# A change to a kernel

A Trainium2 kernel in raw Bass. Each change is traced through the code before it is run; then its result is given, and at the end why.

## The inputs

From the reference program:

~~~python
kernel_name = 'mk_conv_preact_d2_conv_nchw512_r2_f55387'
~~~

The reference program's inputs, by name, type and shape:

~~~text
x: float32 [16, 256, 32, 32]
L0_conv_conv_w: float32 [64, 256, 1, 1]
L0_conv_conv_b: float32 [64]
L0_conv_conv_k_w: float32 [1, 2, 1, 1]
L0_conv_conv_k_b: float32 [1]
L0_conv_conv_k2_w: float32 [1, 2, 1, 1]
L0_conv_conv_k2_b: float32 [1]
L0_conv_conv_kernel_w: float32 [25, 1, 1, 1]
L0_conv_conv_kernel_b: float32 [25]
L0_conv_conv_kernel2_w: float32 [9, 1, 1, 1]
L0_conv_conv_kernel2_b: float32 [9]
L0_conv_adap_bias: float32 [64]
L0_conv_atrous_bias: float32 [64]
L0_conv_fuse_w: float32 [256, 128, 1, 1]
L0_conv_fuse_b: float32 [256]
L1_conv_Wq: float32 [256, 256]
L1_conv_Wkv: float32 [512, 256]
L1_conv_Wout_w: float32 [256, 256]
L1_conv_Wout_b: float32 [256]
L1_conv_rel_h: float32 [31, 16]
L1_conv_rel_w: float32 [31, 16]
~~~

## The kernel

This version passes the check below. Parts that the changes do not touch are left out, as marked.

~~~python
from contextlib import ExitStack
import numpy as np
import concourse.bass as bass
from concourse import mybir
F32 = mybir.dt.float32
BF16 = mybir.dt.bfloat16
ALU = mybir.AluOpType
ACT = mybir.ActivationFunctionType
AX = mybir.AxisListType
N, C, H, W = 16, 256, 32, 32
HW = H * W
HALF = HW // 2
NC2 = C // 128
CM = 64
GROUP = 8
EPS = 1e-5
BATCH = 4
BATCHES = N // BATCH
LO, HI = slice(0, 64), slice(64, 128)
PITCH = W + 2
QUADS = 9
PLANE = QUADS * PITCH
FCH = 4 * PLANE
IMG = CM * FCH + 16
SET = 16 * PLANE
GROUPS = 16
STEP = 7
KROWS = 112
LEAD = 4
RUN = GROUPS * PLANE + 2
COPY = RUN + LEAD
WCOL = 2 * 4 * 2
WIDE = WCOL * 4
WALL = GROUPS * WIDE
PALL = GROUPS * WCOL
WIN = 16
KEYS = WIN * WIN
IN0, IN1 = 8, 24
MORE, LESS = ((0, 0), (0, 1), (2, 1), (3, 1)), ((0, 0), (0, 1), (2, 1))
ACT_UNITS = [MORE, LESS, LESS, MORE]
XS_BEFORE = [0, 8, 14, 20, 28]
CHAINS = [(0, 4), (4, 8), (8, 12), (12, 14), (14, 16)]
WHOLE = 8
COLS = {}
# ... lines 45 to 49 left out
COLUMNS = _at
def build(nc, x, cw_t, columns, wkv, wout_t, out):
    with ExitStack() as ctx:
        def sb(name, shape, dt=F32):
            return ctx.enter_context(nc.sbuf_tensor(name, shape, dt))
        def pb(name, cols):
            return ctx.enter_context(nc.psum_tensor(name, [128, cols], F32))
        def sem(name):
            return ctx.enter_context(nc.semaphore(name))
        fd = nc.dram_tensor("fd", [N * IMG], F32)
        xs = sb("xs", [128, N * NC2 * HW])
        fc = [sb(f"fc{b}", [128, COPY]) for b in range(2)]
        reg = sb("reg", [128, 4096])
        yt = reg[:, 0:1024]
        y2 = [reg[:, 1024:2048], reg[:, 2048:3072]]
        wa = sb("wa", [128, WALL])
        wbuf = [wa[:, :], reg[:, 3072:4096]]
        own = sb("own", [128, 4 * FCH])
        slots = [reg[:, q * FCH:(q + 1) * FCH] for q in range(3)] + \
                [own[:, q * FCH:(q + 1) * FCH] for q in (0, 1, 2, 3, 0)]
        junkt = sb("junkt", [128, 1024])
        wsc = [junkt[:, 512 * b:512 * (b + 1)].rearrange("p (c j m) -> p c j m", c=NC2, j=BATCH) for b in range(2)]
        junk = [junkt[:, 512 * b:512 * (b + 1)].bitcast(BF16) for b in range(2)]
        junkl = [wa[:, 512 * b:512 * (b + 1)].bitcast(BF16) for b in range(2)]
        pre = [sb(f"pre{b}", [128, PALL]) for b in range(2)]
        sv = sb("sv", [128, N * GROUPS * 2])
        at = sb("at", [128, NC2 * C])
        cst = sb("cst", [128, COLUMNS])
        cwt = sb("cw", [128, NC2 * 128])
        cw = cwt[:, :].rearrange("p (c m) -> p c m", c=NC2)
        gmat, fw, fb, wb, cb = (cst[:, COLS[k]] for k in ("gmat", "fw", "fb", "wb", "cb"))
        yb, mixv = cst[:, COLS["yb"]], cst[:, COLS["mix"]]
        sel, mask16 = cst[0:64, COLS["sel"]], cst[0:64, COLS["mask16"]]
        wkc, bkc, onc, mask4 = (cst[0:KROWS, COLS[k]] for k in ("wk", "bk", "on", "mask4"))
        wv, wot = fc[1][:, 0:512], fc[1][:, 512:1024]
        sx = fc[1][0:64, 1024:1536].rearrange("p (n g v) -> p n g v", n=N, v=2)
        sm = sb("sm", [128, 604])
        cut = [0]
        def small(n):
            cut[0] += n
            return sm[:, cut[0] - n:cut[0]]
        mv = small(2 * NC2 * N).rearrange("p (n c s) -> p n c s", n=N, c=NC2)
        gm = small(NC2 * N).rearrange("p (c n) -> p c n", c=NC2)
        bst = small(24 * BATCH).rearrange("p (j c h s) -> p j c h s", j=BATCH, c=NC2, h=2)
        gin = [small(16).rearrange("p (j c s) -> p j c s", j=BATCH, c=NC2) for _ in range(2)]
        gflat = small(16)
        gout = gflat.rearrange("p (j c s) -> p j c s", j=BATCH, c=NC2)
        vareps, rstds = small(8), [small(8) for _ in range(2)]
        gmr = small(8).rearrange("p (c j) -> p c j", c=NC2)
        fbias = small(4)
        gall, gsum, kdom, kab = small(N), small(1), small(2), small(2)
        s12 = small(32).rearrange("p (v n) -> p v n", v=2)
        dk = small(WCOL)[0:KROWS]
        nwb, nwk, nwk4 = small(NC2), small(NC2), small(NC2)
        minus_half = small(NC2 * BATCH)
        epsc = small(1)
        zt = small(16)
        raw = small(NC2 * N)
        accq = small(2 * NC2 * N).rearrange("p (e m) -> p e m", e=2)
        vec = small(4 * NC2 * N).rearrange("p (n c w) -> p n c w", n=N, c=NC2)
        bs = sb("bs", [128, 8 * NC2 * 9])
        l1 = cwt[:, :]
        mean4, l1v, e2, l1r = (l1[:, 8 * k:8 * k + 8] for k in range(4))
        w1 = l1[:, 32:80].rearrange("p (m a b) -> p m a b", a=2, b=3)
        cen = l1[:, 80:112].rearrange("p (m w) -> p m w", w=4)
        gnw = [l1[:, 112 + 32 * b:144 + 32 * b].rearrange("p (c j w) -> p c j w", c=NC2, j=BATCH) for b in range(2)]
        pt = [pb(f"pt{b}", HALF) for b in range(3)]
        pf = [pb(f"pf{c}", HW) for c in range(NC2)]
        px = pb("px", HALF)
        s_const, s_cw = sem("const_loaded"), sem("conv_w_loaded")
        s_x = [sem(f"x_loaded{n}") for n in range(N)]
        s_attw = sem("attention_weights_loaded")
        s_tail = sem("image_tails_zeroed")
        s_fw = [sem(f"f_written{n}") for n in range(N)]
        s_cp = [sem(f"copies_landed{b}") for b in range(2)]
        s_store = sem("stored")
        s_dve, s_pool = sem("dve_step"), sem("pool_step")
        s_zero = sem("pads_zeroed")
        s_fcz = sem("copy_buffers_zeroed")
        s_xs = sem("x_sums_ready")
        s_gin, s_gout = sem("channel_stats_ready"), sem("group_stats_done")
        s_var, s_rstd = sem("variance_ready"), sem("rstd_ready")
        s_gmr, s_gm = sem("shift_ready"), sem("pixel_means_ready")
        s_wsc, s_pbias = sem("scaled_weights_ready"), sem("shift_product_done")
        s_fbias, s_fmm, s_fev = sem("f_bias_ready"), sem("f_products_done"), sem("f_stored")
# ... lines 135 to 139 left out
        s_tap, s_t1, s_y2 = sem("half_tapped"), sem("half_transposed"), sem("y_ready")
# ... lines 141 to 145 left out
        def plane(n, c):
            return xs[:, (n * NC2 + c) * HW:(n * NC2 + c + 1) * HW]
        def image(ap):
            return ap.rearrange("p (r c) -> p r c", c=W)
        def inner_part(engine, n, c):
            img = image(plane(n, c))
            for b in range(2):
                rows = img[:, IN0 + 8 * b:IN0 + 8 * b + 8, IN0:IN1].rearrange("p r (b c) -> p r b c", b=2)
                add = vec[:, n, c, 2 * b:2 * b + 2].unsqueeze(1).unsqueeze(3)
                ins = engine.tensor_tensor(rows, rows, add.to_broadcast([128, 8, 2, 8]), ALU.add)
            return ins
        def wgroup(n, g, r):
            return wbuf[n % 2][0:KROWS, g * WIDE + r * 32:g * WIDE + (r + 1) * 32]
        def wchannel(n, c4):
            return wbuf[n % 2][0:KROWS, :].rearrange("p (k c) -> p k c", c=4)[:, :, c4]
        x_v = x.rearrange("n (c p) h w -> p (n c) (h w)", p=128)
        out_v = out.rearrange("n (c p) h w -> p (n c) (h w)", p=128)
        block = ctx.enter_context(nc.Block())
        @block.sync
        def _(sp):
            for n in range(N):
                sp.dma_start(xs[:, n * NC2 * HW:(n + 1) * NC2 * HW].rearrange("p (c f) -> p c f", c=NC2),
                             x_v[:, n * NC2:(n + 1) * NC2, :]).then_inc(s_x[n], 16)
            sp.wait_ge(s_fcz, 2)
            sp.dma_start(wv.rearrange("p (k c) -> p k c", k=2),
                         wkv[C:2 * C, :].rearrange("(k p) c -> p k c", p=128)).then_inc(s_attw, 16)
            sp.dma_start(wot.rearrange("p (k o) -> p k o", k=2),
                         wout_t.rearrange("(k p) o -> p k o", p=128)).then_inc(s_attw, 16)
            def write_f(n):
                sp.wait_ge(s_fev, n // 2 + 1)
                m = 64 * (n % 2)
                for c4 in range(4):
                    sp.dma_start(bass.AP(fd, n * IMG + c4 * 4 * SET, [[PLANE, GROUPS], [SET, 4], [1, PLANE]]),
                                 slots[n // 2][m + c4:m + c4 + 61:4, :].rearrange("p (h f) -> p h f", h=4)
                                 ).then_inc(s_fw[n], 16)
            def copies(n):
                sp.wait_ge(s_fw[n], 64)
                if n >= 2:
                    sp.wait_ge(s_tap, 2 * (n - 2) + 2)
                for dx in range(5):
                    sp.dma_start(fc[n % 2][dx:dx + 106:STEP, LEAD - dx:LEAD - dx + RUN],
                                 bass.AP(fd, n * IMG, [[SET, 16], [1, RUN]])).then_inc(s_cp[n % 2], 16)
            def store_rows(n, r0, r1):
                src = xs[:, n * NC2 * HW:(n + 1) * NC2 * HW].rearrange("p (c f) -> p c f", c=NC2)
                sp.dma_start(out_v[:, n * NC2:(n + 1) * NC2, r0 * W:r1 * W],
                             src[:, :, r0 * W:r1 * W]).then_inc(s_store, 16)
            def outer(n):
                sp.wait_ge(s_add, 2 * n + 2)
                store_rows(n, 0, IN0)
                store_rows(n, IN1, H)
            def whole(n):
                sp.wait_ge(s_inner, n + 1)
                store_rows(n, 0, H)
            def inner_rows(n):
                sp.wait_ge(s_inner, n + 1)
                store_rows(n, IN0, IN1)
            for n in range(6):
                write_f(n)
            sp.wait_ge(s_tail, 16)
            copies(0)
            write_f(6)
            write_f(7)
            sp.wait_ge(s_smm, 2)
            copies(1)
            write_f(8)
# ... lines 211 to 233 left out
            for n, k in ((15, 2), (14, 3)):
                sp.wait_ge(s_innerd, k)
                if n == 14:
                    sp.wait_ge(s_inner, 15)
                store_rows(n, IN0, IN1)
            sp.wait_ge(s_store, 16 * (10 + 3 * 6))
        @block.gpsimd
        def _(pool):
            steps = [0]
            def link(ins):
                steps[0] += 1
                ins.then_inc(s_pool, 1)
                pool.wait_ge(s_pool, steps[0])
            pool.memset(zt, 0.0)
            pool.memset(minus_half, -0.5)
            pool.memset(epsc, EPS)
            pool.memset(reg[:, :], 0.0).then_inc(s_zero, 1)
            pool.memset(own[:, :], 0.0).then_inc(s_zero, 1)
            def power(k):
                pool.wait_ge(s_var, k + 1)
                pool.tensor_tensor(rstds[k % 2], vareps, minus_half, ALU.pow).then_inc(s_rstd, 1)
            power(0)
            pool.memset(fc[1][:, 1024:COPY], 0.0).then_inc(s_fcz, 1)
            power(1)
            pool.memset(fc[0][:, :], 0.0).then_inc(s_fcz, 1)
            power(2)
            power(3)
            def taps(n):
                if n == 1:
                    pool.wait_ge(s_sv, 1)
                if n == 2:
                    pool.wait_ge(s_sv, 2)
                    pool.wait_ge(s_w0, 2)
                if n >= 3:
                    pool.wait_ge(s_w, n - 2)
                dst = pre[n % 2][0:KROWS, :].rearrange("p (g k v) -> p g k v", g=GROUPS, v=2)
                scale = sv[0:KROWS, n * 32:(n + 1) * 32].rearrange("p (g v) -> p g v", v=2)
                link(pool.tensor_tensor(dst, wkc.rearrange("p (k v) -> p k v", v=2).unsqueeze(1).to_broadcast(
                    [KROWS, GROUPS, 8, 2]), scale.unsqueeze(2).to_broadcast([KROWS, GROUPS, 8, 2]), ALU.mult))
                flat = pre[n % 2][0:KROWS, :].rearrange("p (g k) -> p g k", g=GROUPS)
                pool.tensor_tensor(flat, flat, dk.unsqueeze(1).to_broadcast([KROWS, GROUPS, WCOL]),
                                   ALU.add).then_inc(s_pre, 1)
            def sums(k):
                i0, i1 = CHAINS[k]
                m = NC2 * (i1 - i0)
                cols = slice(NC2 * i0, NC2 * i1)
                pool.wait_ge(s_add, 2 * i1)
                pool.tensor_tensor(accq[:, 0, cols].rearrange("p (n c) -> p n c", c=NC2),
                                   raw[:, cols].rearrange("p (n c) -> p n c", c=NC2),
                                   nwk.unsqueeze(1).to_broadcast([128, i1 - i0, NC2]), ALU.add).then_inc(s_acc, 1)
                pool.wait_ge(s_bs, 2 * i1)
                if k:
# ... lines 286 to 293 left out
            def window_means(k):
# ... lines 295 to 304 left out
                pool.tensor_tensor(gnw[k % 2].rearrange("p c j w -> p j c w")[:, js],
                                   cen[:, 0:m].rearrange("p (j c) w -> p j c w", c=NC2),
                                   l1r[:, 0:m].rearrange("p (j c) -> p j c", c=NC2).unsqueeze(3).to_broadcast(
                                       [128, i1 - i0, NC2, 4]), ALU.mult).then_inc(s_gnw, 1)
            def inner(n):
                for k, (i0, i1) in enumerate(CHAINS):
                    if n == i0:
                        pool.wait_ge(s_vev, k + 1)
                inner_part(pool, n, 0)
                inner_part(pool, n, 1).then_inc(s_inner, 1)
# ... lines 315 to 331 left out
            pool.wait_ge(s_vev, 5)
            inner_part(pool, 14, 1).then_inc(s_inner, 1)
        @block.scalar
        def _(act):
            act.dma_start(cst[:, :], columns).then_inc(s_const, 16)
            act.dma_start(cw, cw_t.rearrange("(c p) m -> p c m", p=128)).then_inc(s_cw, 16)
            act.wait_ge(s_zero, 1)
            act.dma_start(bass.AP(fd, CM * FCH, [[IMG, N], [1, 16]]), zt[0:16, :]).then_inc(s_tail, 16)
            def x_sums(k, u):
                j, c = ACT_UNITS[k][u]
                n = k * BATCH + j
                act.wait_ge(s_x[n], 16)
                if k >= 2 and u == 0:
                    act.wait_ge(s_gout, k - 1)
                for e, (func, scale, dst) in enumerate(((ACT.Copy, 1.0 / HW, mv[:, n, c, 0:1]),
                                                        (ACT.Square, HW ** -0.5, gin[k % 2][:, j, c, 1:2]))):
                    m = XS_BEFORE[k] + 2 * u + e
                    if m >= 2:
                        act.wait_ge(s_xs, m - 1)
                    act.activation(junkl[m % 2], plane(n, c), func, scale=scale, accum_out=dst).then_inc(s_xs, 1)
            def store_f(q):
                k, p = q // 2, q % 2
                act.wait_ge(s_fmm, q + 1)
                act.wait_ge(s_fbias, 2 * (k + 1))
                if q == 0:
                    act.wait_ge(s_zero, 2)
                if q == 7:
                    act.wait_ge(s_fw[6], 64)
                    act.wait_ge(s_fw[7], 64)
                bias = fbias[:, 2 * (k % 2) + p:2 * (k % 2) + p + 1]
                src = pf[p][:, :].rearrange("p (a b c) -> p b a c", b=4, c=W)
                dst = slots[q].rearrange("p (ph k w) -> p ph k w", ph=4, w=PITCH)
                act.activation(dst[:, 2:4, 0:8, 2:PITCH], src[:, 0:2], ACT.Relu, bias=bias)
                act.activation(dst[:, 0:2, 1:9, 2:PITCH], src[:, 2:4], ACT.Relu, bias=bias).then_inc(s_fev, 1)
            def taps(n):
                act.wait_ge(s_pre, n)
                if n == 1:
                    act.wait_ge(s_fw[4], 64)
                    act.wait_ge(s_fw[5], 64)
                if n >= 2:
                    act.wait_ge(s_tap, 2 * (n - 2) + 2)
                for c4 in range(4):
                    ins = act.activation(wchannel(n, c4), pre[n % 2][0:KROWS, :], ACT.Relu, scale=mask4[:, c4:c4 + 1])
                ins.then_inc(s_w, 1)
            def squares(n):
                for c in range(NC2):
                    m = NC2 * n + c
                    act.wait_ge(s_add, m + 1)
                    if m >= 2:
                        act.wait_ge(s_sq, m - 1)
                    act.activation(junk[m % 2], plane(n, c), ACT.Square, bias=nwb[:, c:c + 1],
                                   accum_out=accq[:, 1, m:m + 1]).then_inc(s_sq, 1)
            def group_stats(k):
                m = NC2 * (CHAINS[k][1] - CHAINS[k][0])
                act.wait_ge(s_l1g, k + 1)
                if k:
                    act.wait_ge(s_gnw, k)
                act.activation(mean4[:, 0:m], px[:, 0:m], ACT.Copy, scale=KEYS / HW)
                act.activation(l1v[:, 0:m], px[:, 0:m], ACT.Square, scale=1.0 / HW)
                act.activation(e2[:, 0:m], px[:, 8:8 + m], ACT.Identity, scale=1.0 / HW,
                               bias=epsc).then_inc(s_l1e, 1)
            def inner_vectors(k):
                i0, i1 = CHAINS[k]
                act.wait_ge(s_vec, k + 1)
                src = px[:, 64:96].rearrange("p (c j w) -> p c j w", c=NC2, j=BATCH)[:, :, 0:i1 - i0]
                act.activation(vec[:, i0:i1].rearrange("p n c w -> p c n w"), src, ACT.Copy).then_inc(s_vev, 1)
            for u in range(4):
                x_sums(0, u)
# ... lines 400 to 405 left out
            for u in range(4):
                x_sums(3, u)
            act.wait_ge(s_atm, 1)
            act.activation(at[:, :], pt[1][:, :], ACT.Copy, scale=1.0 / KEYS).then_inc(s_at, 1)
            act.wait_ge(s_p0, 1)
            for c4 in (2, 3):
                ins = act.activation(wchannel(0, c4), pre[0][0:KROWS, :], ACT.Relu, scale=mask4[:, c4:c4 + 1])
            ins.then_inc(s_w0, 1)
            store_f(4)
            taps(1)
            store_f(5)
            store_f(6)
            for n in range(1, N):
# ... lines 419 to 433 left out
        def _(dve):
            steps = [0]
            def link(ins):
                steps[0] += 1
                ins.then_inc(s_dve, 1)
                dve.wait_ge(s_dve, steps[0])
            def x_stats(k, units):
                for j, c in units:
                    n = k * BATCH + j
                    dve.wait_ge(s_x[n], 16)
                    for h in range(2):
                        ins = dve.bn_stats(bst[:, j, c, h, :], plane(n, c)[:, h * HALF:(h + 1) * HALF])
                link(ins)
                for j, c in units:
                    ins = dve.bn_aggr(mv[:, k * BATCH + j, c, :], bst[:, j, c, :, :].rearrange("p h s -> p (h s)"))
                link(ins)
            def group_sums(k):
                m = mv[:, k * BATCH:(k + 1) * BATCH, :, :]
                g = gin[k % 2]
                parts = ((slice(1, 4), 0), (slice(1, 2) if ACT_UNITS[k] is MORE else slice(1, 4, 2), 1))
                for js, c in parts:
                    ins = dve.tensor_tensor(g[:, js, c, 1], m[:, js, c, 0], m[:, js, c, 0], ALU.mult)
                link(ins)
                for js, c in parts:
                    ins = dve.tensor_tensor(g[:, js, c, 1], g[:, js, c, 1], m[:, js, c, 1], ALU.add)
                link(ins)
                dve.wait_ge(s_xs, XS_BEFORE[k + 1])
                dve.tensor_copy(g[:, :, :, 0], m[:, :, :, 0]).then_inc(s_gin, 1)
            def variance(k):
                dve.wait_ge(s_gout, k + 1)
                v = vareps.rearrange("p (j c) -> p j c", c=NC2)
                link(dve.tensor_copy(gflat, px[:, 0:16]))
                link(dve.tensor_tensor(v, gout[:, :, :, 0], gout[:, :, :, 0], ALU.mult))
                link(dve.tensor_tensor(v, gout[:, :, :, 1], v, ALU.subtract))
                dve.tensor_scalar(vareps, vareps, EPS, None, ALU.add).then_inc(s_var, 1)
            def scale(k):
                dve.wait_ge(s_rstd, k + 1)
                r = rstds[k % 2].rearrange("p (j c) -> p j c", c=NC2)
                dve.tensor_tensor(gmr.rearrange("p c j -> p j c"), gout[:, :, :, 0], r, ALU.mult).then_inc(s_gmr, 1)
                g = gm[:, :, k * BATCH:(k + 1) * BATCH]
                m = mv[:, k * BATCH:(k + 1) * BATCH, :, 0].rearrange("p j c -> p c j")
                link(dve.tensor_tensor(g, m, r.rearrange("p j c -> p c j"), ALU.mult))
                dve.wait_ge(s_gmr, k + 1)
                dve.tensor_tensor(g, g, gmr, ALU.subtract).then_inc(s_gm, 1)
            def scaled_weights(k):
                r = rstds[k % 2].rearrange("p (j c) -> p j c", c=NC2)
                if k >= 2:
                    dve.wait_ge(s_fmm, 2 * (k - 1))
                dve.tensor_tensor(wsc[k % 2], cw[:, :, 0:CM].unsqueeze(2).to_broadcast([128, NC2, BATCH, CM]),
                                  r.rearrange("p j c -> p c j").unsqueeze(3).to_broadcast([128, NC2, BATCH, CM]),
                                  ALU.mult).then_inc(s_wsc, 1)
            def f_bias(k):
                dve.wait_ge(s_pbias, k + 1)
                if k >= 2:
                    dve.wait_ge(s_fev, 2 * (k - 1))
                f = fbias[:, 2 * (k % 2):2 * (k % 2) + 2]
                for parts, first in ((LO, 0), (HI, 1)):
                    dve.tensor_scalar(f[parts, :], pt[0][parts, first:4:2], -1.0, cb[parts, :],
                                      ALU.mult, ALU.add).then_inc(s_fbias, 1)
            def constants():
                dve.wait_ge(s_const, 16)
# ... lines 495 to 535 left out
            def masked(n0, n1):
                dve.tensor_tensor(sx[:, n0:n1], mask16.unsqueeze(1).unsqueeze(3).to_broadcast([64, n1 - n0, GROUPS, 2]),
                                  s12[0:64, :, n0:n1].rearrange("p v n -> p n v").unsqueeze(2).to_broadcast(
                                      [64, n1 - n0, GROUPS, 2]), ALU.mult).then_inc(s_sx, 1)
            masked(0, 2)
            masked(2, N)
            dve.wait_ge(s_smm, 1)
            dve.tensor_copy(sv[0:KROWS, 0:64], px[0:KROWS, 0:64]).then_inc(s_sv, 1)
            dve.wait_ge(s_sv, 1)
            dst = pre[0][0:KROWS, :].rearrange("p (g k v) -> p g k v", g=GROUPS, v=2)
            scale0 = sv[0:KROWS, 0:32].rearrange("p (g v) -> p g v", v=2)
            link(dve.tensor_tensor(dst, wkc.rearrange("p (k v) -> p k v", v=2).unsqueeze(1).to_broadcast(
                [KROWS, GROUPS, 8, 2]), scale0.unsqueeze(2).to_broadcast([KROWS, GROUPS, 8, 2]), ALU.mult))
            flat = pre[0][0:KROWS, :].rearrange("p (g k) -> p g k", g=GROUPS)
            dve.tensor_tensor(flat, flat, dk.unsqueeze(1).to_broadcast([KROWS, GROUPS, WCOL]), ALU.add).then_inc(s_p0, 1)
            dve.wait_ge(s_p0, 1)
            for c4 in (0, 1):
                ins = dve.tensor_scalar(wchannel(0, c4), pre[0][0:KROWS, :], mask4[:, c4:c4 + 1], 0.0, ALU.mult, ALU.max)
            ins.then_inc(s_w0, 1)
            dve.wait_ge(s_smm, 2)
            dve.tensor_copy(sv[0:KROWS, 64:512], pt[2][0:KROWS, 64:512]).then_inc(s_sv, 1)
            scaled_weights(3)
            f_bias(3)
            dve.tensor_tensor(fb, pt[0][:, 96:96 + NC2], fb, ALU.add).then_inc(s_fb, 1)
            dve.wait_ge(s_fb, 1)
            def transpose_half(n, h):
                i = 2 * n + h
                dve.wait_ge(s_tap, i + 1)
                if n == 0:
                    dve.wait_ge(s_fw[0], 64)
                    dve.wait_ge(s_fw[1], 64)
                else:
                    dve.wait_ge(s_y2, n)
                dve.transpose(yt[:, h * HALF:(h + 1) * HALF], pt[i % 3][:, :]).then_inc(s_t1, 1)
            def order_image(n):
                dve.wait_ge(s_t1, 2 * n + 2)
                if n < 2:
                    for q in range(2, 6):
                        dve.wait_ge(s_fw[q], 64)
                else:
                    dve.wait_ge(s_fuse, 2 * (n - 2) + 2)
                src = yt.rearrange("p (s q m) -> p q s m", s=4, m=8)
                dve.transpose(y2[n % 2], src).then_inc(s_y2, 1)
            def add(n, c):
                m = NC2 * n + c
                dve.wait_ge(s_fuse, m + 1)
                dve.scalar_tensor_tensor(out=plane(n, c), in0=pf[c][:, :], scalar=fb[:, c:c + 1], in1=plane(n, c),
                                         op0=ALU.add, op1=ALU.add, accum_out=raw[:, m:m + 1]).then_inc(s_add, 1)
            def block_sums(n, c):
                m = NC2 * n + c
                dve.wait_ge(s_add, m + 1)
                src = image(plane(n, c))[:, 4:28, 4:28].rearrange("p (a r) (b c) -> p a b r c", a=3, b=3)
                if n >= 8:
                    dve.wait_ge(s_gnw, 1 if n < 12 else 2)
                dve.reduce_sum(bs[:, 9 * (m % 16):9 * (m % 16) + 9].rearrange("p (a b) -> p a b", a=3), src, AX.XY).then_inc(s_bs, 1)
            for n in range(N):
                transpose_half(n, 0)
# ... lines 593 to 610 left out
        def _(pe):
            pe.wait_ge(s_const, 16)
            pe.wait_ge(s_cw, 16)
            def groups(k):
                pe.wait_ge(s_gin, k + 1)
                pe.matmul(px[:, 0:16], gmat, gin[k % 2].rearrange("p j c s -> p (j c s)"),
                          start=True, stop=True).then_inc(s_gout, 1)
            def shifts(k):
                pe.wait_ge(s_gmr, k + 1)
                for c in range(NC2):
                    mm = pe.matmul(pt[0][:, 0:4], cw[:, c, :], gmr[:, c, :], start=(c == 0), stop=(c == NC2 - 1))
                mm.then_inc(s_pbias, 1)
            def f_pair(q, halves=(0, 1)):
                k, p = q // 2, q % 2
                pe.wait_ge(s_wsc, k + 1)
                if k >= 1:
                    pe.wait_ge(s_fev, q - 1)
                for h in halves:
                    for c in range(NC2):
# ... lines 630 to 633 left out
                if halves[-1]:
                    mm.then_inc(s_fmm, 1)
            for k in range(2):
                groups(k)
# ... lines 638 to 644 left out
            for c in range(NC2):
                for e in range(NC2):
                    mm = pe.matmul(pt[1][:, C * c:C * (c + 1)], wv[:, C * e + 128 * c:C * e + 128 * (c + 1)],
                                   wot[:, C * e:C * (e + 1)], start=(e == 0), stop=(e == NC2 - 1))
            mm.then_inc(s_atm, 1)
            pe.wait_ge(s_gm, BATCHES)
            for c in range(NC2):
                mm = pe.matmul(px[:, 64:64 + N], cw[:, c, :], gm[:, c, :], start=(c == 0), stop=(c == NC2 - 1))
            mm.then_inc(s_gmm, 1)
            f_pair(4, (0,))
            pe.wait_ge(s_fbias, 6)
# ... lines 656 to 658 left out
            flat = fc[1][0:64, 1024:1536]
            pe.matmul(px[0:KROWS, 0:64], sel, flat[:, 0:64], start=True, stop=True).then_inc(s_smm, 1)
            pe.wait_ge(s_sx, 2)
            pe.matmul(pt[2][0:KROWS, 64:512], sel, flat[:, 64:512], start=True, stop=True).then_inc(s_smm, 1)
            shifts(3)
            f_pair(4, (1,))
            def taps(n, h):
                i = 2 * n + h
                if h == 0:
                    pe.wait_ge(s_cp[n % 2], 80 * (n // 2 + 1))
                    if n == 0:
                        pe.wait_ge(s_w0, 2)
                        pe.wait_ge(s_fb, 1)
                    else:
                        pe.wait_ge(s_w, n)
                if i == 1:
                    pe.wait_ge(s_at, 1)
                if i == 2:
                    pe.wait_ge(s_sv, 2)
                if i >= 3:
                    pe.wait_ge(s_t1, i - 2)
                for s in range(2):
                    for r in range(2):
                        for j in range(4):
                            g = 8 * h + 4 * s + j
                            o = LEAD + g * PLANE + r * PITCH
                            rhs = fc[n % 2][0:KROWS, o:o + 8 * PITCH].rearrange("p (k w) -> p k w", w=PITCH)[:, :, 0:W]
                            mm = pe.matmul(pt[i % 3][32 * j:32 * j + 32, 256 * s:256 * s + 256], wgroup(n, g, r), rhs,
                                           start=(r == 0), stop=(r == 1), tile_position=(0, 32 * j))
                mm.then_inc(s_tap, 1)
            def fuse(n, c):
                if c == 0:
                    pe.wait_ge(s_y2, n + 1)
                if n == 0:
                    pe.wait_ge(s_fev, 2 * BATCHES - 1 + c)
                else:
                    pe.wait_ge(s_add, 2 * n - 1 + c)
                for h in range(2):
                    mm = pe.matmul(pf[c][:, h * HALF:(h + 1) * HALF], fw[:, 128 * c:128 * (c + 1)],
                                   y2[n % 2][:, h * HALF:(h + 1) * HALF], start=True, stop=True)
                mm.then_inc(s_fuse, 1)
            def group_product(k):
                i0, i1 = CHAINS[k]
                pe.wait_ge(s_acc, k + 1)
                pe.wait_ge(s_sq, 2 * i1)
                if k:
                    pe.wait_ge(s_vev, k)
                m = NC2 * (i1 - i0)
                pe.matmul(px[:, 0:16].rearrange("p (e m) -> p e m", e=2)[:, :, 0:m], gmat,
                          accq[:, :, NC2 * i0:NC2 * i1], start=True, stop=True).then_inc(s_l1g, 1)
            def attention(k):
                pe.wait_ge(s_gnw, k + 1)
                size = 4 * (CHAINS[k][1] - CHAINS[k][0])
                for o in range(NC2):
                    for c in range(NC2):
                        src = gnw[k % 2].rearrange("p c j w -> p c (j w)")[:, c, 0:size]
                        mm = pe.matmul(px[:, 64 + 16 * o:64 + 16 * o + size], at[:, C * c + 128 * o:C * c + 128 * (o + 1)],
                                       src, start=(c == 0), stop=(c == NC2 - 1))
                mm.then_inc(s_vec, 1)
            for n in range(N):
                taps(n, 0)
# ... lines 720 to 738 left out
def kernel(**inputs):
    import concourse.bacc as bacc
    from concourse.bass_utils import run_bass_kernel_spmd as run
    a = {k: np.ascontiguousarray(v) for k, v in inputs.items()}
    w1, w2 = a["L0_conv_conv_kernel_w"].reshape(5, 5), a["L0_conv_conv_kernel2_w"].reshape(3, 3)
    b1, b2 = a["L0_conv_conv_kernel_b"].reshape(5, 5), a["L0_conv_conv_kernel2_b"].reshape(3, 3)
    wk, bk, on = (np.zeros((128, 2, 4, 2), np.float32) for _ in range(3))
    mask4 = np.zeros((128, 4), np.float32)
    for c4 in range(4):
        for ph in range(4):
            for dx in range(5):
                p = STEP * (c4 * 4 + ph) + dx
                mask4[p, c4] = 1.0
                for r in range(2):
                    for rho in range(4):
                        dy = ph + 4 * r - rho
                        if 0 <= dy <= 4:
                            wk[p, r, rho, 0], bk[p, r, rho, 0], on[p, r, rho, 0] = w1[dy, dx], b1[dy, dx], 1.0
                            if dy % 2 == 0 and dx % 2 == 0:
                                wk[p, r, rho, 1], bk[p, r, rho, 1] = w2[dy // 2, dx // 2], b2[dy // 2, dx // 2]
                                on[p, r, rho, 1] = 1.0
    row = np.arange(128)
    sel = np.zeros((128, KROWS), np.float32)
    mask16 = np.zeros((128, GROUPS), np.float32)
    for ch in range(CM):
        mask16[ch, ch // 4] = 1.0
        for p in range(KROWS):
            if p // STEP // 4 == ch % 4 and p % STEP < 5:
                sel[ch, p] = 1.0
    group_mean = (row[:, None] // GROUP == row[None, :] // GROUP).astype(np.float32) / GROUP
    j, s, v, c4 = row // 32, row // 8 % 4, row // 4 % 2, row % 4
    order = v * CM + 4 * (4 * s + j) + c4
    fw_t = a["L0_conv_fuse_w"].reshape(C, 2 * CM).T[order]
    y_bias = np.concatenate([a["L0_conv_adap_bias"], a["L0_conv_atrous_bias"]])[order].reshape(128, 1)
    mix = np.concatenate([a["L0_conv_conv_k_w"].reshape(-1), a["L0_conv_conv_k_b"],
                          a["L0_conv_conv_k2_w"].reshape(-1), a["L0_conv_conv_k2_b"]])
    conv_b = a["L0_conv_conv_b"].reshape(CM, 1)
    cw_t = a["L0_conv_conv_w"].reshape(CM, C).T
    parts = {"gmat": group_mean, "fw": fw_t, "sel": sel, "mask16": mask16, "wk": wk.reshape(128, -1),
             "bk": bk.reshape(128, -1), "on": on.reshape(128, -1), "mask4": mask4, "mix": np.tile(mix, (128, 1)),
# ... lines 779 to 789 left out
    args = [nc.dram_tensor(k, v.shape, mybir.dt.from_np(v.dtype), kind="ExternalInput").ap()
            for k, v in arrays.items()]
    out = nc.dram_tensor("out_dram", (N, C, H, W), F32, kind="ExternalOutput").ap()
# ... lines 793 to 795 left out
~~~

## The check

Each version is built for the chip and then run in the instruction-level simulator with its race detector on. The run must end, and the outputs must be finite and agree with the reference within bounds. A version can fail by a data race, a semaphore race, a deadlock, NaN or inf, wrong values, a read of memory that it has not written, or a refusal by the build. The simulator fills memory that was never written with NaN and refuses most reads of bytes that still belong to an earlier tile.

## Change 1, to the kernel above

~~~diff
--- before.py
+++ after.py
@@ -17,19 +17,19 @@
 BATCH = 4
 BATCHES = N // BATCH
 LO, HI = slice(0, 64), slice(64, 128)
-PITCH = W + 2
+PITCH = 17
 QUADS = 9
 PLANE = QUADS * PITCH
-FCH = 4 * PLANE
-IMG = CM * FCH + 16
+SPLIT = 8
+FCH = SPLIT * PLANE
+IMG = CM * FCH
 SET = 16 * PLANE
 GROUPS = 16
-STEP = 7
-KROWS = 112
+KROWS = 96
 LEAD = 4
-RUN = GROUPS * PLANE + 2
+RUN = GROUPS * PLANE
 COPY = RUN + LEAD
-WCOL = 2 * 4 * 2
+WCOL = 2 * 4 * 2 * 2
 WIDE = WCOL * 4
 WALL = GROUPS * WIDE
 PALL = GROUPS * WCOL
@@ -59,14 +59,14 @@
         fd = nc.dram_tensor("fd", [N * IMG], F32)
         xs = sb("xs", [128, N * NC2 * HW])
         fc = [sb(f"fc{b}", [128, COPY]) for b in range(2)]
-        reg = sb("reg", [128, 4096])
+        reg = sb("reg", [128, 3072 + WALL])
         yt = reg[:, 0:1024]
         y2 = [reg[:, 1024:2048], reg[:, 2048:3072]]
         wa = sb("wa", [128, WALL])
-        wbuf = [wa[:, :], reg[:, 3072:4096]]
-        own = sb("own", [128, 4 * FCH])
+        wbuf = [wa[:, :], reg[:, 3072:3072 + WALL]]
+        own = sb("own", [128, 5 * FCH])
         slots = [reg[:, q * FCH:(q + 1) * FCH] for q in range(3)] + \
-                [own[:, q * FCH:(q + 1) * FCH] for q in (0, 1, 2, 3, 0)]
+                [own[:, q * FCH:(q + 1) * FCH] for q in range(5)]
         junkt = sb("junkt", [128, 1024])
         wsc = [junkt[:, 512 * b:512 * (b + 1)].rearrange("p (c j m) -> p c j m", c=NC2, j=BATCH) for b in range(2)]
         junk = [junkt[:, 512 * b:512 * (b + 1)].bitcast(BF16) for b in range(2)]
@@ -83,7 +83,7 @@
         wkc, bkc, onc, mask4 = (cst[0:KROWS, COLS[k]] for k in ("wk", "bk", "on", "mask4"))
         wv, wot = fc[1][:, 0:512], fc[1][:, 512:1024]
         sx = fc[1][0:64, 1024:1536].rearrange("p (n g v) -> p n g v", n=N, v=2)
-        sm = sb("sm", [128, 604])
+        sm = sb("sm", [128, 620])
         cut = [0]
         def small(n):
             cut[0] += n
@@ -103,7 +103,6 @@
         nwb, nwk, nwk4 = small(NC2), small(NC2), small(NC2)
         minus_half = small(NC2 * BATCH)
         epsc = small(1)
-        zt = small(16)
         raw = small(NC2 * N)
         accq = small(2 * NC2 * N).rearrange("p (e m) -> p e m", e=2)
         vec = small(4 * NC2 * N).rearrange("p (n c w) -> p n c w", n=N, c=NC2)
@@ -119,7 +118,6 @@
         s_const, s_cw = sem("const_loaded"), sem("conv_w_loaded")
         s_x = [sem(f"x_loaded{n}") for n in range(N)]
         s_attw = sem("attention_weights_loaded")
-        s_tail = sem("image_tails_zeroed")
         s_fw = [sem(f"f_written{n}") for n in range(N)]
         s_cp = [sem(f"copies_landed{b}") for b in range(2)]
         s_store = sem("stored")
@@ -155,9 +153,12 @@
                 ins = engine.tensor_tensor(rows, rows, add.to_broadcast([128, 8, 2, 8]), ALU.add)
             return ins
         def wgroup(n, g, r):
-            return wbuf[n % 2][0:KROWS, g * WIDE + r * 32:g * WIDE + (r + 1) * 32]
+            return wbuf[n % 2][0:KROWS, g * WIDE + r * 64:g * WIDE + (r + 1) * 64]
         def wchannel(n, c4):
-            return wbuf[n % 2][0:KROWS, :].rearrange("p (k c) -> p k c", c=4)[:, :, c4]
+            cols = wbuf[n % 2][0:KROWS, :].rearrange("p (k t o c) -> p k t o c", t=2, o=16, c=2)
+            return cols[:, :, c4 // 2, :, c4 % 2]
+        def taps_of(n):
+            return pre[n % 2][0:KROWS, :].rearrange("p (k o) -> p k o", o=16)
         x_v = x.rearrange("n (c p) h w -> p (n c) (h w)", p=128)
         out_v = out.rearrange("n (c p) h w -> p (n c) (h w)", p=128)
         block = ctx.enter_context(nc.Block())
@@ -175,16 +176,16 @@
                 sp.wait_ge(s_fev, n // 2 + 1)
                 m = 64 * (n % 2)
                 for c4 in range(4):
-                    sp.dma_start(bass.AP(fd, n * IMG + c4 * 4 * SET, [[PLANE, GROUPS], [SET, 4], [1, PLANE]]),
-                                 slots[n // 2][m + c4:m + c4 + 61:4, :].rearrange("p (h f) -> p h f", h=4)
+                    sp.dma_start(bass.AP(fd, n * IMG + c4 * SPLIT * SET, [[PLANE, GROUPS], [SET, SPLIT], [1, PLANE]]),
+                                 slots[n // 2][m + c4:m + c4 + 61:4, :].rearrange("p (h f) -> p h f", h=SPLIT)
                                  ).then_inc(s_fw[n], 16)
             def copies(n):
                 sp.wait_ge(s_fw[n], 64)
                 if n >= 2:
                     sp.wait_ge(s_tap, 2 * (n - 2) + 2)
-                for dx in range(5):
-                    sp.dma_start(fc[n % 2][dx:dx + 106:STEP, LEAD - dx:LEAD - dx + RUN],
-                                 bass.AP(fd, n * IMG, [[SET, 16], [1, RUN]])).then_inc(s_cp[n % 2], 16)
+                for k in range(3):
+                    sp.dma_start(fc[n % 2][32 * k:32 * k + 32, LEAD - k:LEAD - k + RUN],
+                                 bass.AP(fd, n * IMG, [[SET, 32], [1, RUN]])).then_inc(s_cp[n % 2], 16)
             def store_rows(n, r0, r1):
                 src = xs[:, n * NC2 * HW:(n + 1) * NC2 * HW].rearrange("p (c f) -> p c f", c=NC2)
                 sp.dma_start(out_v[:, n * NC2:(n + 1) * NC2, r0 * W:r1 * W],
@@ -201,7 +202,6 @@
                 store_rows(n, IN0, IN1)
             for n in range(6):
                 write_f(n)
-            sp.wait_ge(s_tail, 16)
             copies(0)
             write_f(6)
             write_f(7)
@@ -244,18 +244,17 @@
                 steps[0] += 1
                 ins.then_inc(s_pool, 1)
                 pool.wait_ge(s_pool, steps[0])
-            pool.memset(zt, 0.0)
             pool.memset(minus_half, -0.5)
+            for b in range(2):
+                pool.memset(fc[b][:, RUN:COPY], 0.0).then_inc(s_fcz, 1)
             pool.memset(epsc, EPS)
-            pool.memset(reg[:, :], 0.0).then_inc(s_zero, 1)
+            pool.memset(reg[:, 0:3 * FCH], 0.0).then_inc(s_zero, 1)
             pool.memset(own[:, :], 0.0).then_inc(s_zero, 1)
             def power(k):
                 pool.wait_ge(s_var, k + 1)
                 pool.tensor_tensor(rstds[k % 2], vareps, minus_half, ALU.pow).then_inc(s_rstd, 1)
             power(0)
-            pool.memset(fc[1][:, 1024:COPY], 0.0).then_inc(s_fcz, 1)
             power(1)
-            pool.memset(fc[0][:, :], 0.0).then_inc(s_fcz, 1)
             power(2)
             power(3)
             def taps(n):
@@ -269,7 +268,7 @@
                 dst = pre[n % 2][0:KROWS, :].rearrange("p (g k v) -> p g k v", g=GROUPS, v=2)
                 scale = sv[0:KROWS, n * 32:(n + 1) * 32].rearrange("p (g v) -> p g v", v=2)
                 link(pool.tensor_tensor(dst, wkc.rearrange("p (k v) -> p k v", v=2).unsqueeze(1).to_broadcast(
-                    [KROWS, GROUPS, 8, 2]), scale.unsqueeze(2).to_broadcast([KROWS, GROUPS, 8, 2]), ALU.mult))
+                    [KROWS, GROUPS, 16, 2]), scale.unsqueeze(2).to_broadcast([KROWS, GROUPS, 16, 2]), ALU.mult))
                 flat = pre[n % 2][0:KROWS, :].rearrange("p (g k) -> p g k", g=GROUPS)
                 pool.tensor_tensor(flat, flat, dk.unsqueeze(1).to_broadcast([KROWS, GROUPS, WCOL]),
                                    ALU.add).then_inc(s_pre, 1)
@@ -335,8 +334,6 @@
         def _(act):
             act.dma_start(cst[:, :], columns).then_inc(s_const, 16)
             act.dma_start(cw, cw_t.rearrange("(c p) m -> p c m", p=128)).then_inc(s_cw, 16)
-            act.wait_ge(s_zero, 1)
-            act.dma_start(bass.AP(fd, CM * FCH, [[IMG, N], [1, 16]]), zt[0:16, :]).then_inc(s_tail, 16)
             def x_sums(k, u):
                 j, c = ACT_UNITS[k][u]
                 n = k * BATCH + j
@@ -355,14 +352,13 @@
                 act.wait_ge(s_fbias, 2 * (k + 1))
                 if q == 0:
                     act.wait_ge(s_zero, 2)
-                if q == 7:
-                    act.wait_ge(s_fw[6], 64)
-                    act.wait_ge(s_fw[7], 64)
                 bias = fbias[:, 2 * (k % 2) + p:2 * (k % 2) + p + 1]
-                src = pf[p][:, :].rearrange("p (a b c) -> p b a c", b=4, c=W)
-                dst = slots[q].rearrange("p (ph k w) -> p ph k w", ph=4, w=PITCH)
-                act.activation(dst[:, 2:4, 0:8, 2:PITCH], src[:, 0:2], ACT.Relu, bias=bias)
-                act.activation(dst[:, 0:2, 1:9, 2:PITCH], src[:, 2:4], ACT.Relu, bias=bias).then_inc(s_fev, 1)
+                src = pf[p][:, :].rearrange("p (a b u s) -> p b s a u", b=4, u=16, s=2)
+                dst = slots[q].rearrange("p (h s k w) -> p h s k w", h=4, s=2, w=PITCH)
+                for col in range(2):
+                    act.activation(dst[:, 2:4, col, 0:8, 1:17], src[:, 0:2, col], ACT.Relu, bias=bias)
+                    ins = act.activation(dst[:, 0:2, col, 1:9, 1:17], src[:, 2:4, col], ACT.Relu, bias=bias)
+                ins.then_inc(s_fev, 1)
             def taps(n):
                 act.wait_ge(s_pre, n)
                 if n == 1:
@@ -371,7 +367,7 @@
                 if n >= 2:
                     act.wait_ge(s_tap, 2 * (n - 2) + 2)
                 for c4 in range(4):
-                    ins = act.activation(wchannel(n, c4), pre[n % 2][0:KROWS, :], ACT.Relu, scale=mask4[:, c4:c4 + 1])
+                    ins = act.activation(wchannel(n, c4), taps_of(n), ACT.Relu, scale=mask4[:, c4:c4 + 1])
                 ins.then_inc(s_w, 1)
             def squares(n):
                 for c in range(NC2):
@@ -409,7 +405,7 @@
             act.activation(at[:, :], pt[1][:, :], ACT.Copy, scale=1.0 / KEYS).then_inc(s_at, 1)
             act.wait_ge(s_p0, 1)
             for c4 in (2, 3):
-                ins = act.activation(wchannel(0, c4), pre[0][0:KROWS, :], ACT.Relu, scale=mask4[:, c4:c4 + 1])
+                ins = act.activation(wchannel(0, c4), taps_of(0), ACT.Relu, scale=mask4[:, c4:c4 + 1])
             ins.then_inc(s_w0, 1)
             store_f(4)
             taps(1)
@@ -545,12 +541,12 @@
             dst = pre[0][0:KROWS, :].rearrange("p (g k v) -> p g k v", g=GROUPS, v=2)
             scale0 = sv[0:KROWS, 0:32].rearrange("p (g v) -> p g v", v=2)
             link(dve.tensor_tensor(dst, wkc.rearrange("p (k v) -> p k v", v=2).unsqueeze(1).to_broadcast(
-                [KROWS, GROUPS, 8, 2]), scale0.unsqueeze(2).to_broadcast([KROWS, GROUPS, 8, 2]), ALU.mult))
+                [KROWS, GROUPS, 16, 2]), scale0.unsqueeze(2).to_broadcast([KROWS, GROUPS, 16, 2]), ALU.mult))
             flat = pre[0][0:KROWS, :].rearrange("p (g k) -> p g k", g=GROUPS)
             dve.tensor_tensor(flat, flat, dk.unsqueeze(1).to_broadcast([KROWS, GROUPS, WCOL]), ALU.add).then_inc(s_p0, 1)
             dve.wait_ge(s_p0, 1)
             for c4 in (0, 1):
-                ins = dve.tensor_scalar(wchannel(0, c4), pre[0][0:KROWS, :], mask4[:, c4:c4 + 1], 0.0, ALU.mult, ALU.max)
+                ins = dve.tensor_scalar(wchannel(0, c4), taps_of(0), mask4[:, c4:c4 + 1], 0.0, ALU.mult, ALU.max)
             ins.then_inc(s_w0, 1)
             dve.wait_ge(s_smm, 2)
             dve.tensor_copy(sv[0:KROWS, 64:512], pt[2][0:KROWS, 64:512]).then_inc(s_sv, 1)
@@ -574,8 +570,11 @@
                         dve.wait_ge(s_fw[q], 64)
                 else:
                     dve.wait_ge(s_fuse, 2 * (n - 2) + 2)
-                src = yt.rearrange("p (s q m) -> p q s m", s=4, m=8)
-                dve.transpose(y2[n % 2], src).then_inc(s_y2, 1)
+                src = yt.rearrange("p (s k q m) -> p k q s m", s=8, k=4, m=4)
+                dst = y2[n % 2].rearrange("p (k a r u s) -> p k r s a u", k=4, a=2, r=4, s=2)
+                for k in range(4):
+                    ins = dve.transpose(dst[:, k], src[:, k])
+                ins.then_inc(s_y2, 1)
             def add(n, c):
                 m = NC2 * n + c
                 dve.wait_ge(s_fuse, m + 1)
@@ -665,7 +664,7 @@
             def taps(n, h):
                 i = 2 * n + h
                 if h == 0:
-                    pe.wait_ge(s_cp[n % 2], 80 * (n // 2 + 1))
+                    pe.wait_ge(s_cp[n % 2], 48 * (n // 2 + 1))
                     if n == 0:
                         pe.wait_ge(s_w0, 2)
                         pe.wait_ge(s_fb, 1)
@@ -677,14 +676,14 @@
                     pe.wait_ge(s_sv, 2)
                 if i >= 3:
                     pe.wait_ge(s_t1, i - 2)
-                for s in range(2):
+                for s in range(4):
                     for r in range(2):
-                        for j in range(4):
-                            g = 8 * h + 4 * s + j
+                        for j in range(2):
+                            g = 8 * h + 2 * s + j
                             o = LEAD + g * PLANE + r * PITCH
-                            rhs = fc[n % 2][0:KROWS, o:o + 8 * PITCH].rearrange("p (k w) -> p k w", w=PITCH)[:, :, 0:W]
-                            mm = pe.matmul(pt[i % 3][32 * j:32 * j + 32, 256 * s:256 * s + 256], wgroup(n, g, r), rhs,
-                                           start=(r == 0), stop=(r == 1), tile_position=(0, 32 * j))
+                            rhs = fc[n % 2][0:KROWS, o:o + 8 * PITCH].rearrange("p (k w) -> p k w", w=PITCH)[:, :, 0:16]
+                            mm = pe.matmul(pt[i % 3][64 * j:64 * j + 64, 128 * s:128 * s + 128], wgroup(n, g, r), rhs,
+                                           start=(r == 0), stop=(r == 1), tile_position=(0, 64 * j))
                 mm.then_inc(s_tap, 1)
             def fuse(n, c):
                 if c == 0:
@@ -742,32 +741,33 @@
     a = {k: np.ascontiguousarray(v) for k, v in inputs.items()}
     w1, w2 = a["L0_conv_conv_kernel_w"].reshape(5, 5), a["L0_conv_conv_kernel2_w"].reshape(3, 3)
     b1, b2 = a["L0_conv_conv_kernel_b"].reshape(5, 5), a["L0_conv_conv_kernel2_b"].reshape(3, 3)
-    wk, bk, on = (np.zeros((128, 2, 4, 2), np.float32) for _ in range(3))
+    wk, bk, on = (np.zeros((128, 2, 4, 2, 2), np.float32) for _ in range(3))
     mask4 = np.zeros((128, 4), np.float32)
     for c4 in range(4):
         for ph in range(4):
-            for dx in range(5):
-                p = STEP * (c4 * 4 + ph) + dx
+            for e in range(6):
+                p = 32 * (e // 2) + 8 * c4 + 2 * ph + e % 2
                 mask4[p, c4] = 1.0
                 for r in range(2):
                     for rho in range(4):
-                        dy = ph + 4 * r - rho
-                        if 0 <= dy <= 4:
-                            wk[p, r, rho, 0], bk[p, r, rho, 0], on[p, r, rho, 0] = w1[dy, dx], b1[dy, dx], 1.0
-                            if dy % 2 == 0 and dx % 2 == 0:
-                                wk[p, r, rho, 1], bk[p, r, rho, 1] = w2[dy // 2, dx // 2], b2[dy // 2, dx // 2]
-                                on[p, r, rho, 1] = 1.0
+                        for sig in range(2):
+                            dy, dx = ph + 4 * r - rho, e - sig
+                            if 0 <= dy <= 4 and 0 <= dx <= 4:
+                                o = (p, r, rho, sig)
+                                wk[o][0], bk[o][0], on[o][0] = w1[dy, dx], b1[dy, dx], 1.0
+                                if dy % 2 == 0 and dx % 2 == 0:
+                                    wk[o][1], bk[o][1], on[o][1] = w2[dy // 2, dx // 2], b2[dy // 2, dx // 2], 1.0
     row = np.arange(128)
     sel = np.zeros((128, KROWS), np.float32)
     mask16 = np.zeros((128, GROUPS), np.float32)
     for ch in range(CM):
         mask16[ch, ch // 4] = 1.0
         for p in range(KROWS):
-            if p // STEP // 4 == ch % 4 and p % STEP < 5:
+            if p % 32 // 8 == ch % 4:
                 sel[ch, p] = 1.0
     group_mean = (row[:, None] // GROUP == row[None, :] // GROUP).astype(np.float32) / GROUP
-    j, s, v, c4 = row // 32, row // 8 % 4, row // 4 % 2, row % 4
-    order = v * CM + 4 * (4 * s + j) + c4
+    j, t, s, v, c = row // 64, row // 32 % 2, row // 4 % 8, row // 2 % 2, row % 2
+    order = v * CM + 4 * (2 * s + j) + 2 * t + c
     fw_t = a["L0_conv_fuse_w"].reshape(C, 2 * CM).T[order]
     y_bias = np.concatenate([a["L0_conv_adap_bias"], a["L0_conv_atrous_bias"]])[order].reshape(128, 1)
     mix = np.concatenate([a["L0_conv_conv_k_w"].reshape(-1), a["L0_conv_conv_k_b"],
~~~

### Trace

1. Hunks in order.
- Constants: PITCH 34→17, PLANE 306→153, SPLIT=8, FCH 1224 unchanged, IMG=78336, SET=2448, KROWS=96, RUN=2448, COPY=2452, WCOL=32, WIDE=128, WALL=2048, PALL=512.
- SBUF: `reg` has 5120 columns, `own` five slots, `sm` 620; `zt` and `s_tail` go.
- `wgroup`, `wchannel`, `taps_of`: 64 output columns per group and row step.
- SP: `write_f` has 8 parts; `copies` has three DMAs of 32 rows; the tail wait goes.
- Pool: memsets of `fc` columns 2448:2452 move early; `reg` is zeroed to 3672; broadcasts are 16 wide.
- ACT: tail DMA and its wait go; `store_f` has four activations, and its q==7 waits go; tap inputs are reshaped.
- DVE: broadcasts and tap inputs change; `order_image` has four transposes.
- PE: wait 48, 64-column tiles, N=128.
- Host: `wk/bk/on`, `sel`, `order`.

2. Space. Per partition in bytes: `xs` 131072, `fc` 19616, `reg` 20480, `wa` 8192, `own` 24480, `junkt` 4096, `pre` 4096, `sv` 2048, `at` 2048, `cw` 1024, `sm` 2480, `bs` 576, sum 220208, plus `cst`, whose width is partly left out. The named fields suggest roughly 2.4 KiB, total about 222.6 KB. The old set, with `fc` 39216, `reg` 16384, `wa` 4096, `own` 19584 and `pre` 2048, gives about 227 KB. The new one is several KB smaller than the passing one, and both lie under 229376. `small` calls add to 600 both before and now (minus 16 for `zt`, plus 16 for `dk`), within 620.

3. Does `store_f` put pixels where the taps look? Source `"p (a b u s) -> p b s a u"` gives y=4a+b, x=2u+s. Padded y+2: b=0,1 go to h=2,3 at k=a; b=2,3 go to h=0,1 at k=a+1. Padded x+2=2(u+1)+s goes to phase s, column u+1, which is `1:17`. Both sides are [128,2,8,16], three free dims. Last element: k=8, column 16, index 152 of 153. The four writes cover both phases, and `s_fev` sits on the last in ACT's strict FIFO. Pads come from the memsets: slots 0..2 take `reg` 0:3672 exactly, slots 3..7 take all of `own`; `act.wait_ge(s_zero, 2)` precedes the first store.

4. Removed waits. q==7 guarded the reuse of own slot 0 by slots 3 and 7; now slot 7 is own slot 4, so nothing is reused. The ACT `s_zero>=1` wait guarded `zt`, which is gone; `epsc` is memset before `own`, whose increment ACT awaits at q==0, ahead of `group_stats`. The tail bytes in DRAM were for RUN+2; now 31*2448+2448=78336=IMG, so no copy passes the image.

5. DRAM write. `[[PLANE,16],[SET,8],[1,153]]` at offset c4*8*SET takes partitions m+c4 step 4 (16 rows) as [16,8,153]. Over four c4 values, 4*8*16*153=78336 elements, every byte of the image. `copies` waits `s_fw[n]` 64, the full four DMAs, which the Trainium skill on DMA requires before landed data can be relied on.

6. Does a matmul read unwritten `fc` bytes? Rows 0:96 come from three DMAs of 32. Copy k=0 writes 4..2451, k=1 3..2450, k=2 2..2449. Lowest read is column 4. Highest: g=15, r=1, o=4+2295+17=2316, last element 2316+119+15=2450. For k=2 column 2450 is not in the copy; the memset of 2448:2452 left zero there. Neither `wv`, `wot` (to 1024) nor `sx` (to 1536) touches it. `o+8*PITCH`=2452=COPY, in bounds. Column 17 of a row is the next row's or plane's column 0, a zero pad, as needed.

7. Order of those memsets. `sp.wait_ge(s_fcz, 2)` precedes the `wv` DMA and hence all copies; exactly two increments exist, both with no dependency before them, so neither an early pass nor a hang appears. PE reads after `s_cp`, issued after that wait. The dropped zeroing of `fc[1]` 1024:1536 is replaced by `masked(0,2)` and `masked(2,N)` writing all 512 columns of partitions 0:64, the only ones read, under `s_sx` (the wait before the first `sel` product lies in left-out lines).

8. Semaphore counts. Three DMAs make 48; images 0, 2, 14 need 48, 96, 384. `copies(n)` waits `s_tap>=2(n-2)+2`, so increments for n+2 cannot fill the wait for n. `copies(1)` over `wv`, `wot`, `sx` follows `s_smm>=2`.

9. Weights. `pre` is (g, r, rho, sig, v), 32 per group. `wchannel` views 2048 columns as 32×(2,16,2), selected [96,32,16], equal to `taps_of`. Output row inside 64 is 32t+8rho+4sig+2v+c. Four c4 cover every column, so none is unwritten. `wbuf[1]` at 3072:5120 still overlaps slot 2 (2448:3672), held back by `s_fw[4]` and `s_fw[5]`. `wa` columns below 1024 are also `junkl`; DVE's `group_sums(3)` waits `s_xs` 28, all sums, before its writes. Whether the unseen `dk` lines in `constants` follow WCOL is left out and not guessed.

10. Tap arithmetic. Output x=2u+sig, tap dx, needs padded 2u+e with e=sig+dx in 0..5: copy e//2, phase e%2. Host row 32*(e//2)+8*c4+2*ph+e%2 equals copy row c4*8+2*ph+phase. dy=ph+4r-rho. All 96 rows get a mask, and `sel` matches p%32//8. Good.

11. PSUM groups. Order at s=0: r0 j0, r0 j1, r1 j0, r1 j1. The start on j1 writes partitions 64..127, j0 0..63. By the Trainium skill on PSUM, `first_mm` clears bits by bank and written quadrant, so j0's sum survives; s=1 begins after s=0 is complete. Column 64j matches the output's start partition, one row tile, K=96, M=64, N=128. First trip g=0,1; middle h=0,s=3: 6,7; last h=1,s=3: 14,15.

12. Transposes. First: `yt[32B+a, 128S+32k+b]`, S=4h+s, a=16*(row parity)+w, b=(rho,sig,v,c). Second for k=0: source order (q 8, S 8, m 4); block q lands on partition 4S+m and free (q, a). Destination order r,s,a,u with strides 32,1,128,2 gives pixel row 8k+4a+rho and column 2u+sig. Last k=3 adds 768; the highest index is 768+128+96+30+1=1023. Partition 64j+32t+4S+2v+c matches `order` = v*64+4(2S+j)+2t+c.

13. Is that destination legal? It has four free dims beyond the partition; the skill's SBUF page gives a 4-D tensor layout with the partition count apart, so it fits if transpose carries the full layout. The skill does not say this for transpose. Differing in/out shapes already occurred: [128,32,4,8] into [128,1024]. The strided output is new and cannot be closed from the print.

14. Synchronisation of the four transposes: all after `s_t1` and the `s_fuse`/`s_fw` waits, in DVE's FIFO, increment on the last. They write disjoint bytes and only read `yt`. `transpose_half(n)` waits `s_y2>=n` before overwriting `yt`.

15. Pool and DVE broadcasts are [96,16,16,2] on 512 columns; `sv` copies read PSUM rows 0:96, all written by the 96-column `sel`.

16. Weighing. No fault follows from the printed lines. The riskiest new read is column 2450 of the k=2 rows, closed by `pool.memset(fc[b][:, RUN:COPY], 0.0)`. Left open are the four-dim transpose output and the unseen constants. The forecast is a pass, with a build refusal as the likeliest alternative.

Verdict before the run: it passes the check (chance of passing: 80 in 100).

### Result

The version failed with a data race.

~~~text
RaceCondition: Single-core race (core 0)
READ(sm) without proper synchronization with prior op WRITE(sm) which is Pool instruction #5, but this READ is only synchronized with Pool instructions through #4.
Prior Instruction I-284 :  PL Memset out=[dt.float32@sm_set+367:[[620, 128], [1, 8]]] mode=Const constant=3204448256 
Current Instruction I-291 :  PL TensorTensor wait:S[variance_ready]>=1 out=[dt.float32@sm_set+248:[[620, 128], [1, 8]]] in=[dt.float32@sm_set+240:[[620, 128], [1, 8]], dt.float32@sm_set+367:[[620, 128], [1, 8]]] op=AluOpType.pow  update:S[rstd_ready]++1
~~~

## Trying a fix

The message names a Pool memset of eight columns at 367 with constant 3204448256, the bits of -0.5: `minus_half`. It is Pool instruction #5; the `ALU.pow` in `power(0)` reads it while ordered only through #4. Its wait is `s_var`, which DVE raises after `s_gout`, `s_gin` and ACT's `s_xs`. Before the change, ACT passed `act.wait_ge(s_zero, 1)` ahead of those sums, so the chain carried completion of Pool's `reg` memset, and of `minus_half` before it. The change deleted that wait with the tail DMA, treating `zt` as its only reader. Program order on Pool does not supply the link. The repair has to supply a completion wait or an explicit drain before `power(0)`; Pool itself is a place for it, since it is the reader. `epsc` stays covered by ACT's `s_zero` wait for 2 at `q == 0`.

~~~diff
--- before.py
+++ after.py
@@ -254,4 +254,5 @@
                 pool.wait_ge(s_var, k + 1)
                 pool.tensor_tensor(rstds[k % 2], vareps, minus_half, ALU.pow).then_inc(s_rstd, 1)
+            pool.wait_ge(s_zero, 2)
             power(0)
             power(1)
~~~

Both `s_zero` increments come from Pool memsets issued before the new wait and after `minus_half`, and neither depends on another engine. The count of 2 is therefore reachable, cannot deadlock, and orders the constant before all four `power` calls. No space or other count changes. The remaining risk is a fault hidden behind this early race: the strided four-part transpose, the left-out constants, or the new tap layout. The printed arithmetic for these holds. Chance of passing: 82 in 100.

The patched version passed the check.

The patched version passed, so the `minus_half` read is now ordered and the strided transposes were accepted; it was not run on a chip. `pool.wait_ge(s_zero, 2)` cures the reported race and keeps the whole change. By the order of increments a count of 1 would cover `minus_half`, untested here; 2 also makes `power(0)` wait for the `own` memset.

## Why change 1 failed

The message decides the rule: Pool program order alone does not count, so a completion wait or an explicit drain must cover the write. Before the change the detour through ACT, DVE and PE supplied it.

Likely only the checker objects. Both operands cover 128 partitions from the same start, so each core reads what it wrote itself. The Trainium skill's GPSIMD page describes stale reads of partitions that a different core wrote. On a chip: not run.

The trace in hindsight. Step 4 went wrong. It said: "The ACT `s_zero>=1` wait guarded `zt`, which is gone". It listed the wait's direct client and one neighbour, `epsc`, but not what the wait passed on through ACT, DVE and PE. It assumed that a wait has only the purpose of the DMA beneath it.

The printed helpers allowed the check. `power` has one wait, `s_var`; walking back through `variance`, `groups`, `group_sums` and `x_sums` reaches no Pool increment once the ACT wait is gone. Some of the lines that call these helpers are left out; that nothing in them supplies the link rests on the message. The `s_zero` wait in `store_f` is not on that path, nor is SP's wait on `s_fcz`. No step asked who orders `minus_half` before `power(0)`; step 7 treated only the `fc` memsets.

Step 13 left the strided four-part transpose output open. It also stands in the patched version, so build and simulator accept it. The space comparison and the `small` total of 600 hold. Step 16's pass fell with step 4.

To carry over. When a change in raw Bass deletes a cross-engine wait together with its DMA, check every pair of conflicting accesses whose order may have run through that wait, on whichever engines they are, for a remaining wait chain. This includes two Pool instructions that were ordered only by way of other engines.
